# A change to a kernel

A Trainium2 kernel in Tile for eight cores. Each change is traced through the code before it is run; then its result is given, and at the end why.

## The inputs

From the reference program:

~~~python
kernel_name = 'mk_prb_d1_jaxref_r4_6e888b'
~~~

The reference program's inputs, by name, type and shape, before any split over the cores:

~~~text
L0_attn_x: bfloat16 [8, 1024, 256]
L0_attn_Wq: bfloat16 [256, 256]
L0_attn_bq: bfloat16 [256]
L0_attn_Wk: bfloat16 [256, 256]
L0_attn_bk: bfloat16 [256]
L0_attn_Wv: bfloat16 [256, 256]
L0_attn_bv: bfloat16 [256]
L0_attn_Wo: bfloat16 [256, 256]
L0_attn_bo: bfloat16 [256]
L0_ffn_Wg: bfloat16 [256, 8]
L0_ffn_W1: bfloat16 [8, 256, 352]
L0_ffn_W2: bfloat16 [8, 256, 352]
L0_ffn_W3: bfloat16 [8, 352, 256]
L0_ffn_Ws1: bfloat16 [256, 704]
L0_ffn_Ws2: bfloat16 [256, 704]
L0_ffn_Ws3: bfloat16 [704, 256]
~~~

## The kernel

This version passes the check below.

~~~python
import numpy as np
import ml_dtypes
import concourse.bass as bass
import concourse.tile as tile
from concourse import mybir
from concourse.libnrt import PhysicalAddress, get_dma_mask_from_physical, logical_to_physical_core_id
F32 = mybir.dt.float32
BF16 = mybir.dt.bfloat16
I32 = mybir.dt.int32
U32 = mybir.dt.uint32
U16 = mybir.dt.uint16
AF = mybir.ActivationFunctionType
OP = mybir.AluOpType
AX = mybir.AxisListType
EN = mybir.EngineType
NB = 8
WIN = 2
NK = WIN * 128
SHIFT = 60.0
KEYUP = 30.0
CAP = 336
NT = 3
ROWS = 128 * NT
SLOTS = 8 * ROWS
CHUNKS = ((6, 8), (4, 6), (2, 4), (0, 1), (1, 2))
NOSYNC = mybir.DependencyInfo(mybir.DependencyClass.NoSync, mybir.DependencyReason.DATA)
def input_shard_spec():
    return {"L0_attn_x": (("core_a", "core_b", "hbm"), None, None)}
def _consts(nc):
    bf = ml_dtypes.bfloat16
    c = {}
    c["ident"] = np.eye(128, dtype=np.float32)
    c["utri"] = np.triu(np.ones((128, 128), np.float32), 1)
    c["i8"] = np.broadcast_to(np.arange(8), (128, NB, 8))
    c["it24"] = np.broadcast_to(np.arange(8 * NT), (128, 8 * NT))
    c["it128"] = np.broadcast_to(np.arange(128), (128, 128))
    c["blk"] = np.broadcast_to(np.tile(np.arange(NB), 2), (128, 2 * NB))
    p = np.arange(128)
    c["cols"] = np.stack([p, 0.25 * (p // 16 % 2 == 0), 0.25 * (p // 16 % 2 == 1)], 1)
    slope = 2.0 ** (-np.arange(16) / 16.0)
    rel = (1024 - NK + p[:, None] + 128 * np.arange(WIN)[None, :]) - 1023.0
    c["ebias"] = np.exp(rel[:, :, None] * slope + KEYUP).astype(np.float32).astype(bf)
    c["hsel"] = p[:, None] // 16 == np.arange(8)[None, :]
    c["lastb"] = np.broadcast_to((slope.reshape(2, 8, 1) * np.arange(-7, 1)).astype(bf).astype(np.float32), (128, 2, 8, 8))
    cols, at = {}, 0
    parts = []
    for k, v in c.items():
        v2 = np.asarray(v, np.float32).reshape(128, -1)
        cols[k] = (at, v2.shape[1])
        at += v2.shape[1]
        parts.append(v2)
    tab = np.concatenate(parts, 1)
    tab = np.pad(tab, ((0, 0), (0, -tab.shape[1] % 16))).astype(bf)
    rel_d = nc.inline_tensor(np.concatenate([np.arange(1024) - 1023.0, slope]).astype(np.float32).reshape(1, 1040), name="c_rel")
    return nc.inline_tensor(tab, name="c_tab"), tab.shape[1], cols, rel_d
def kernel(tc, ins, outs):
    nc = tc.nc
    w = {k.split("_")[-1]: v for k, v in ins.items()}
    with (
        tc.sbuf_pool(name="big", bufs=1) as big,
        tc.sbuf_pool(name="work", bufs=3) as work,
    ):
        osb = big.tile([128, NB, 256], BF16, name="osb")
        with tc.manual_schedule():
            with tc.psum_pool(name="psa", bufs=1) as ps:
                S = _front(tc, nc, w, big, work, ps, _consts(nc))
            with tc.psum_pool(name="psb", bufs=1, reuse_waits="tile") as ps:
                _experts(tc, nc, big, work, ps, S)
            with tc.psum_pool(name="psc", bufs=1, reuse_waits="tile") as ps:
                _tail(tc, nc, big, work, ps, osb, S)
        with tc.sbuf_pool(name="rv", bufs=1) as rv:
            _gather(tc, nc, outs[0], rv, osb)
class _State:
    pass
class _Guard:
    def __init__(self, nc, big, work, S, hsel, lastb, ident, ones, ov):
        self.nc, self.big, self.work, self.S = nc, big, work, S
        self.hsel, self.lastb, self.ident, self.ones, self.ov = hsel, lastb, ident, ones, ov
    def last_keys(self):
        V, S = self.nc.vector, self.S
        self.kl = self.big.tile([128, 2, 8, 8], BF16, name="kl")
        self.kt = self.big.tile([128, 2, 8], BF16, name="klt")
        for o in range(2):
            V.tensor_tensor(out=self.kt[:, o], in0=S.kT[:, 2 * o, NK - 8:], in1=S.kT[:, 2 * o + 1, NK - 8:], op=OP.add)
        for o in range(2):
            V.tensor_tensor(out=self.kl[:, o], in0=self.hsel.unsqueeze(2).to_broadcast([128, 8, 8]), in1=self.kt[:, o].unsqueeze(1).to_broadcast([128, 8, 8]), op=OP.mult)
        self.lb = self.big.tile([128, NB, 2, 8], F32, name="lb")
    def lower(self, o, alloc):
        V, T, S = self.nc.vector, self.nc.tensor, self.S
        p = alloc((128, 512), F32, "plb")
        pv = p.rearrange("p (b x) -> p b x", b=NB)
        for b in range(NB):
            T.matmul(pv[:, b], S.qT[:, o, b * 128:(b + 1) * 128], self.kl[:, o].rearrange("p h k -> p (h k)"), start=True, stop=True)
        s = self.work.tile([128, NB, 64], F32, name="lbs", bufs=1)
        V.tensor_tensor(out=s[:], in0=pv, in1=self.lastb[:, o].unsqueeze(1).to_broadcast([128, NB, 64]), op=OP.add)
        V.tensor_reduce(out=self.lb[:, :, o], in_=s[:].rearrange("p b (h k) -> p b h k", k=8), axis=AX.X, op=OP.max)
    def norms(self, a, alloc):
        V, T, S = self.nc.vector, self.nc.tensor, self.S
        p = alloc((128, 128), F32, "pn").rearrange("p (b h) -> p b h", b=NB)
        for b in range(NB):
            for o in range(2):
                T.matmul(p[:, b, 8 * o:8 * o + 8], S.sq[a][:, o, b * 128:(b + 1) * 128], self.hsel, start=True, stop=True)
        if a == 0:
            self.qn = self.big.tile([128, NB, 16], F32, name="qn")
            V.tensor_tensor(out=self.qn[:], in0=p, in1=self.km[:].unsqueeze(1).to_broadcast([128, NB, 16]), op=OP.mult)
            return
        kmx = self.big.tile([128, 16], F32, name="kmx")
        V.tensor_reduce(out=kmx[:], in_=p.rearrange("p b h -> p h b"), axis=AX.X, op=OP.max)
        self.kmb = self.big.tile([128, 16], BF16, name="kmb")
        V.tensor_scalar_mul(self.kmb[:], kmx[:], 1.02 / 16)
    def key_norm1(self, alloc):
        V, T = self.nc.vector, self.nc.tensor
        pt = alloc((128, 64), F32, "pkt").bitcast(BF16)[0:16, :]
        T.transpose(pt, self.kmb[:], self.ident)
        kc = self.big.tile([16, 1], F32, name="kc")
        V.tensor_reduce(out=kc[:], in_=pt, axis=AX.X, op=OP.max)
        self.dgk = self.big.tile([16, 16], BF16, name="dgk")
        V.tensor_scalar_mul(self.dgk[:], self.ident[0:16, 0:16], kc[:])
    def key_norm2(self, alloc):
        V, T = self.nc.vector, self.nc.tensor
        pk = alloc((128, 16), F32, "pkm")
        T.matmul(pk, self.ones[0:16, :], self.dgk[:], start=True, stop=True)
        self.km = self.big.tile([128, 16], F32, name="km")
        V.tensor_copy(out=self.km[:], in_=pk)
    def verdict1(self):
        V = self.nc.vector
        t = self.lb[:].rearrange("p b o h -> p b (o h)")
        V.tensor_scalar(out=t, in0=t, scalar1=106.0, scalar2=112.0, op0=OP.add, op1=OP.min)
        t2 = self.big.tile([128, NB, 16], F32, name="t2")
        self.c = self.big.tile([128, 4], F32, name="okc")
        V.tensor_tensor(out=t2[:], in0=t, in1=t, op=OP.mult)
        V.tensor_reduce(out=self.c[:, 1:2], in_=t, axis=AX.XY, op=OP.min)
        V.tensor_tensor(out=t2[:], in0=t2[:], in1=self.qn[:], op=OP.subtract)
        V.tensor_reduce(out=self.c[:, 2:3], in_=self.ov[:], axis=AX.XY, op=OP.max)
        V.tensor_reduce(out=self.c[:, 0:1], in_=t2[:], axis=AX.XY, op=OP.min)
    def verdict2(self):
        V, c = self.nc.vector, self.c
        self.ok = self.big.tile([128, 1], BF16, name="ok")
        V.tensor_scalar(out=c[:, 3:4], in0=c[:, 0:1], scalar1=0.0, scalar2=None, op0=OP.is_ge)
        V.scalar_tensor_tensor(out=c[:, 3:4], in0=c[:, 1:2], scalar=90.0, in1=c[:, 3:4], op0=OP.is_ge, op1=OP.mult)
        V.scalar_tensor_tensor(out=self.ok[:], in0=c[:, 2:3], scalar=0.5, in1=c[:, 3:4], op0=OP.is_lt, op1=OP.mult)
    def verdict3(self, alloc):
        V, T = self.nc.vector, self.nc.tensor
        p = alloc((128, 1), F32, "pok")
        T.matmul(p[0:1, :], self.ok[:], self.ones[:, 0:1], start=True, stop=True)
        ff = self.big.tile([1, 1], F32, name="ff")
        V.tensor_scalar(out=ff[:], in0=p[0:1, :], scalar1=127.5, scalar2=None, op0=OP.is_lt)
        self.flag = self.big.tile([1, 1], I32, name="flag")
        V.tensor_copy(out=self.flag[:], in_=ff[:])
class _Attention:
    def __init__(self, nc, big, work, ps, S, o, bufs, halves=()):
        self.nc, self.work, self.ps, self.S, self.o, self.bufs, self.halves = nc, work, ps, S, o, bufs, halves
        self.units = [(qt, r, jj) for qt in (3, 2, 1, 0) for r in range(2) for jj in range(2)]
        self.sc, self.pt, self.av = {}, {}, {}
    def score(self, u):
        if u >= len(self.units):
            return
        T, S, o = self.nc.tensor, self.S, self.o
        qt, r, jj = self.units[u]
        self.sc[u] = self.ps.tile([128, 2, WIN, 256], F32, name="sc", tag="d", bufs=self.bufs)
        for wi in range(WIN):
            for j2 in range(2):
                rows = slice(64 * jj + 32 * j2, 64 * jj + 32 * j2 + 32)
                T.matmul(self.sc[u][:, j2, wi], S.kT[rows, 2 * o + r, wi * 128:(wi + 1) * 128], S.qT[rows, o, qt * 256:(qt + 1) * 256], start=True, stop=True, tile_position=(rows.start, 0))
    def exp(self, u):
        if u >= len(self.units):
            return
        self.pt[u] = self.work.tile([128, 2, WIN, 256], BF16, name="pt", bufs=5)
        self.nc.scalar.activation(out=self.pt[u][:], in_=self.sc[u][:], func=AF.Exp, bias=self.S.nshift[:, 0:1])
    def weigh(self, u):
        T, S, o = self.nc.tensor, self.S, self.o
        qt, r, jj = self.units[u]
        if jj == 0:
            return
        nh = 2 if qt in self.halves else 1
        if r == 0:
            self.av[qt] = self.ps.tile([128, nh, 2, 256 // nh], F32, name="av", tag="av")
        for wi in range(WIN):
            for j in range(4):
                T.matmul(self.av[qt][32 * j:32 * j + 32, :, r], S.vp[:, wi, 8 * o + 2 * j + r, :], self.pt[u - 1 + j // 2][:, j % 2, wi].rearrange("p (h q) -> p h q", h=nh), start=(wi == 0), stop=(wi == WIN - 1), tile_position=(0, 32 * j))
        if r == 1:
            self.post(qt, nh)
    def post(self, qt, nh):
        V, nb, hs = self.nc.vector, 8 // nh, range(nh)
        t = [self.work.tile([128, 2, nb, 32], F32, name="avt", bufs=2) for h in hs]
        rz = [self.work.tile([128, 2, nb], F32, name="rz", bufs=2) for h in hs]
        u = [self.work.tile([128, nb, 2, 16], BF16, name="un", bufs=2) for h in hs]
        for h in hs:
            V.transpose(out=t[h][:].rearrange("p r b i -> p (r b i)"), in_=self.av[qt][:, h].rearrange("p r q -> p (r q)"))
        for h in hs:
            V.reciprocal(out=rz[h][:], in_=t[h][:, :, :, 16])
        for h in hs:
            V.tensor_tensor(out=u[h][:].rearrange("p b r d -> p r b d"), in0=t[h][:, :, :, 0:16], in1=rz[h][:].unsqueeze(3).to_broadcast([128, 2, nb, 16]), op=OP.mult)
        for h in hs:
            at = qt * 256 + h * 32 * nb
            V.transpose(out=self.S.aT[:, self.o, at:at + 32 * nb], in_=u[h][:].rearrange("p b r d -> p (b r d)"))
    def begin(self):
        self.score(0)
        self.exp(0)
        self.score(1)
    def run(self, gaps, after=None):
        n = len(self.units)
        gaps = list(gaps)
        def gap():
            if gaps:
                for f in gaps.pop(0):
                    f()
        for u in range(n):
            self.exp(u + 1)
            gap()
            self.score(u + 2)
            self.weigh(u)
            if after and u % 4 == 3:
                after(self.units[u][0])
        while gaps:
            gap()
    def score_pair(self, p):
        if 2 * p >= len(self.units):
            return
        T, S, o = self.nc.tensor, self.S, self.o
        qt, r, _ = self.units[2 * p]
        for u in (2 * p, 2 * p + 1):
            self.sc[u] = self.ps.tile([128, 2, WIN, 256], F32, name="sc", tag="d", bufs=self.bufs)
        for wi in range(WIN):
            for j in range(4):
                rows = slice(32 * j, 32 * j + 32)
                T.matmul(self.sc[2 * p + j // 2][:, j % 2, wi], S.kT[rows, 2 * o + r, wi * 128:(wi + 1) * 128], S.qT[rows, o, qt * 256:(qt + 1) * 256], start=True, stop=True, tile_position=(32 * j, 0))
    def run_pairs(self, gaps, last):
        self.score_pair(0)
        for p, (before, mid, behind) in enumerate(gaps):
            self.exp(2 * p)
            self.exp(2 * p + 1)
            for f in before:
                f()
            self.score_pair(p + 1)
            for f in mid:
                f()
            self.weigh(2 * p + 1)
            for f in behind:
                f()
        last()
def _front(tc, nc, w, big, work, ps, cd):
    V, A, G, T = nc.vector, nc.scalar, nc.gpsimd, nc.tensor
    tab_d, ntab, cols, rel_d = cd
    S = _State()
    S.rel_d = rel_d
    def pf(shape=(128, 512), dt=F32, name="pf"):
        return ps.tile(list(shape), dt, name=name, tag="f", bufs=3)
    def small(shape, name, dt=F32):
        return big.tile(list(shape), dt, name=name)
    PAIRS = (3, 2, 0, 1)
    x_sb = big.tile([128, NB, 256], BF16, name="x_sb")
    xv = w["x"][0].rearrange("(b p) c -> p b c", p=128)
    for i in PAIRS:
        nc.sync.dma_start(out=x_sb[:, 2 * i:2 * i + 2, :], in_=xv[:, 2 * i:2 * i + 2, :])
    tab = big.tile([128, ntab], BF16, name="tab")
    A.dma_start(out=tab[:], in_=tab_d[:, :])
    wg = big.tile([128, 2, 8], BF16, name="wg")
    A.dma_start(out=wg[:], in_=w["Wg"].rearrange("(c p) d -> p c d", p=128))
    def tcol(n):
        return tab[:, cols[n][0]:cols[n][0] + cols[n][1]]
    ident, utri, it24, it128, blk = [tcol(n) for n in ("ident", "utri", "it24", "it128", "blk")]
    i8 = tcol("i8").rearrange("p (b e) -> p b e", e=8)
    ebias = tcol("ebias").rearrange("p (w h) -> p w h", h=16)
    wraw = big.tile([128, 3, 2, 256], BF16, name="wraw")
    for i in (1, 0, 2):
        nc.sync.dma_start(out=wraw[:, i], in_=w[("Wq", "Wk", "Wv")[i]].rearrange("(c p) d -> p c d", p=128))
    ws = big.tile([128, 2, 2, 704], BF16, name="ws")
    for i in range(2):
        nc.sync.dma_start(out=ws[:, i], in_=w["Ws%d" % (i + 1)].rearrange("(c p) h -> p c h", p=128))
    w3 = big.tile([128, 8, 3, 256], BF16, name="w3")
    ws3 = big.tile([128, 6, 256], BF16, name="ws3")
    G.memset(w3[0:32, :, 2, :], 0.0)
    G.memset(ws3[0:64, 5, :], 0.0)
    bias = big.tile([4, 128], BF16, name="bias")
    G.dma_start(out=bias[0:2, :], in_=w["bq"].rearrange("(o p) -> o p", p=128))
    G.dma_start(out=bias[2:4, :], in_=w["bv"].rearrange("(o p) -> o p", p=128))
    bo = big.tile([1, 256], BF16, name="bo")
    G.dma_start(out=bo[:], in_=w["bo"].rearrange("(a d) -> a d", a=1))
    mhalf = big.tile([128, NB], F32, name="mhalf")
    V.memset(mhalf[:], -0.5)
    S.nshift = big.tile([128, 2], F32, name="nshift")
    V.memset(S.nshift[:], -SHIFT)
    S.one = big.tile([128, 1], F32, name="one")
    V.memset(S.one[:], 1.0)
    ones = big.tile([128, 128], BF16, name="ones")
    V.memset(ones[:], 1.0)
    junk = big.tile([128, 512], BF16, name="junk")
    V.memset(junk[:], 0.0)
    ue = S.ue = big.tile([128, 6, ROWS], BF16, name="ue")
    V.memset(ue[:, :, CAP:], 0.0)
    def warm(n):
        p = pf((128, 512), F32, "warm")
        for _ in range(n):
            T.matmul(p[:], junk[:, 0:128], junk[:], start=True, stop=True)
    xnd = nc.dram_tensor("xnd", [1024, 256], BF16)
    st = small([128, NB, 6], "st")
    mv = small([128, NB, 2], "mv")
    rstd = small([128, NB], "rstd")
    xn = big.tile([128, NB, 256], BF16, name="xn")
    xT = big.tile([128, 2, 1024], BF16, name="xT", tag="xa")
    xnT = big.tile([128, 2, 1024], BF16, name="xnT")
    col = small([128, 3], "col")
    bc = small([128, 4], "bc")
    def stats(i):
        for b in (2 * i, 2 * i + 1):
            V.bn_stats(out=st[:, b, :], in_=x_sb[:, b, :])
        for b in (2 * i, 2 * i + 1):
            V.bn_aggr(out=mv[:, b, :], in_=st[:, b, :])
        sl = slice(2 * i, 2 * i + 2)
        V.tensor_scalar_add(rstd[:, sl], mv[:, sl, 1], 1e-5)
        G.tensor_tensor(out=rstd[:, sl], in0=rstd[:, sl], in1=mhalf[:, sl], op=OP.pow)
    def norm(i, eng):
        sl = slice(2 * i, 2 * i + 2)
        for b in (2 * i, 2 * i + 1):
            eng.tensor_scalar(out=xn[:, b, :], in0=x_sb[:, b, :], scalar1=mv[:, b, 0:1], scalar2=rstd[:, b:b + 1], op0=OP.subtract, op1=OP.mult)
        nc.sync.dma_start(out=xnd[256 * i:256 * i + 256, :].rearrange("(b p) c -> p b c", p=128), in_=xn[:, sl])
    def flip(src, dst, i, eng=A):
        p = pf((128, 2, 256), BF16, "tp")
        for b in range(2):
            for c in range(2):
                T.transpose(p[:, c, b * 128:(b + 1) * 128], src[:, 2 * i + b, c * 128:(c + 1) * 128], ident)
        (A.copy if eng is A else V.tensor_copy)(out=dst[:, :, i * 256:(i + 1) * 256], in_=p[:])
    k0 = 1024 - NK
    qT = S.qT = big.tile([128, 2, 1024], BF16, name="qT")
    kT = S.kT = big.tile([128, 4, NK], BF16, name="kT")
    vp = S.vp = big.tile([128, WIN, 16, 32], BF16, name="vp")
    pqs = {}
    def qproj(o, h, alloc=pf):
        p = alloc((128, 512), F32, "pq")
        for c in range(2):
            T.matmul(p[:], wraw[:, 0, c, o * 128:(o + 1) * 128], xnT[:, c, h * 512:(h + 1) * 512], start=(c == 0), stop=(c == 1))
        pqs[o, h] = p
    def qout(o, h, eng):
        dst, p = qT[:, o, h * 512:(h + 1) * 512], pqs[o, h]
        if eng is A:
            A.activation(out=dst, in_=p[:], func=AF.Identity, bias=bc[:, o:o + 1])
        else:
            V.tensor_scalar_add(dst, p[:], bc[:, o:o + 1])
    S.sq = [None, big.tile([128, 2, 1024], BF16, name="sqk")]
    def kproj(o, h, alloc=pf):
        p = alloc((128, 512), F32, "pk")
        for c in range(2):
            T.matmul(p[:], wraw[:, 1, c, o * 128:(o + 1) * 128], xnT[:, c, h * 512:(h + 1) * 512], start=(c == 0), stop=(c == 1))
        pqs["k", o, h] = p
    def ksq(o, h):
        A.activation(out=S.sq[1][:, o, h * 512:(h + 1) * 512], in_=pqs["k", o, h][:], func=AF.Square)
    def kout(o, r, eng):
        p = pqs["k", o, 1][:, 512 - NK:]
        if eng is A:
            A.activation(out=kT[:, 2 * o + r, :], in_=p, func=AF.Copy, scale=col[:, 1 + r:2 + r])
        else:
            V.tensor_scalar_mul(kT[:, 2 * o + r, :], p, col[:, 1 + r:2 + r])
    def vproj():
        p = pf((128, 2, 256), F32, "pv")
        for wi in range(WIN):
            for c in range(2):
                T.matmul(p[:, wi], xnT[:, c, k0 + wi * 128:k0 + (wi + 1) * 128], wraw[:, 2, c], start=(c == 0), stop=(c == 1))
        pqs["v"] = p
    def vout(wi):
        V.tensor_tensor(out=vp[:, wi, :, 0:16], in0=pqs["v"][:, wi].rearrange("p (h d) -> p h d", d=16), in1=ebias[:, wi].unsqueeze(2).to_broadcast([128, 16, 16]), op=OP.mult)
    def load12(i):
        nc.sync.dma_start(out=w12[:, i], in_=w["W%d" % (i + 1)].rearrange("e (c p) h -> p e c h", p=128))
    w12 = big.tile([128, 2, 8, 2, 352], BF16, name="w12")
    B3 = [128, NB, 8]
    csum = small([128, 8], "csum")
    lg, t8, t82 = small(B3, "lg"), small(B3, "t8"), small(B3, "t82")
    warm(5)
    for i in PAIRS:
        flip(x_sb, xT, i)
    stats(3)
    V.tensor_copy(out=col[:], in_=tcol("cols"))
    stats(2)
    norm(3, V)
    pbt = pf((128, 4), BF16, "pb")
    T.transpose(pbt[:], bias[:], ident[0:4, 0:4])
    warm(1)
    flip(xn, xnT, 3)
    warm(2)
    stats(0)
    norm(2, V)
    V.tensor_copy(out=bc[:], in_=pbt[:])
    flip(xn, xnT, 2)
    kproj(0, 1)
    stats(1)
    kout(0, 0, V)
    kout(0, 1, V)
    qproj(0, 1)
    qout(0, 1, A)
    V.tensor_copy(out=S.sq[1][:, 0, 512:], in_=pqs["k", 0, 1][:])
    pr = pf((128, 9, 8), F32, "pr")
    for c in range(2):
        T.matmul(pr[:, 8], ones[:], wg[:, c], start=(c == 0), stop=(c == 1))
    for b in range(NB):
        for c in range(2):
            T.matmul(pr[:, b], xT[:, c, b * 128:(b + 1) * 128], wg[:, c], start=(c == 0), stop=(c == 1))
    att = _Attention(nc, big, work, ps, S, 0, 2)
    att.begin()
    vproj()
    V.tensor_copy(out=csum[:], in_=pr[:, 8])
    for wi in range(WIN):
        G.tensor_copy(out=vp[:, wi, :, 16:32], in_=ebias[:, wi].unsqueeze(2).to_broadcast([128, 16, 16]))
    load12(0)
    norm(0, G)
    norm(1, G)
    G.tensor_tensor(out=S.sq[1][:, 0, 512:], in0=S.sq[1][:, 0, 512:], in1=S.sq[1][:, 0, 512:], op=OP.mult)
    load12(1)
    wo = big.tile([128, 2, 256], BF16, name="wo")
    idc = S.idc = big.tile([128, 128], BF16, name="idc")
    G.tensor_copy(out=idc[:], in_=ident)
    for k in range(2):
        nc.sync.dma_start(out=w3[:, :, k, :], in_=w["W3"][:, 128 * k:128 * k + 128].rearrange("e p c -> p e c"))
    nc.sync.dma_start(out=w3[32:128, :, 2, :], in_=w["W3"][:, 256:352].rearrange("e p c -> p e c"))
    nc.sync.dma_start(out=ws3[:, 0:5, :], in_=w["Ws3"][0:640, :].rearrange("(k p) c -> p k c", p=128))
    nc.sync.dma_start(out=ws3[64:128, 5, :], in_=w["Ws3"][640:704, :])
    nc.sync.dma_start(out=wo[:], in_=w["Wo"].rearrange("(o p) c -> p o c", p=128))
    V.tensor_tensor(out=t8[:], in0=csum[:].unsqueeze(1).to_broadcast(B3), in1=mv[:, :, 0].unsqueeze(2).to_broadcast(B3), op=OP.mult)
    V.tensor_tensor(out=lg[:], in0=pr[:, 0:8], in1=t8[:], op=OP.subtract)
    top = small(B3, "top")
    idx = small(B3, "idx", U32)
    for b in range(NB):
        V.max(out=top[:, b], in_=lg[:, b])
    vout(0)
    vout(1)
    for b in range(NB):
        V.max_index(out=idx[:, b], in_max=top[:, b], in_values=lg[:, b])
    P2 = [128, 2, NB]
    idf = small(P2, "idf")
    V.tensor_copy(out=idf[:], in_=idx[:, :, 0:2].rearrange("p b k -> p k b"))
    m = small([128, 2, NB, 8], "m")
    for k in range(2):
        V.tensor_tensor(out=m[:, k], in0=i8, in1=idf[:, k].unsqueeze(2).to_broadcast(B3), op=OP.is_equal)
    mb = small([128, NB * 8], "mb", BF16)
    V.tensor_tensor(out=mb[:].rearrange("p (b e) -> p b e", e=8), in0=m[:, 0], in1=m[:, 1], op=OP.add)
    pos, q, ov, sp, st_, slot = [small(P2, n) for n in ("pos", "q", "ov", "sp", "st_", "slot")]
    sloti = S.sloti = small(P2, "sloti", I32)
    nt = 8 * NT
    oht = big.tile([128, 2 * NB, nt], BF16, name="oht")
    ohp = big.tile([128, 2 * NB, 128], BF16, name="ohp", tag="oh")
    tr = big.tile([128, 2 * NB, 2, nt], BF16, name="tr")
    spb, stb = small([128, 2 * NB], "spb", BF16), small([128, 2 * NB], "stb", BF16)
    tokf, toki = small([128, nt], "tokf"), small([128, nt], "toki", I32)
    xgs = S.xgs = big.tile([128, nt, 256], BF16, name="xgs")
    def dispatch1():
        pp = pf((128, NB * 8), F32, "pp")
        T.matmul(pp[:], utri, mb[:], start=True, stop=False)
        for s in range(1, NB):
            T.matmul(pp[:, 8 * s:], ones[:], mb[:, 0:64 - 8 * s], start=False, stop=(s == NB - 1))
        for k in range(2):
            V.tensor_tensor(out=(t8, t82)[k][:], in0=pp[:].rearrange("p (b e) -> p b e", e=8), in1=m[:, k], op=OP.mult)
        for k in range(2):
            V.reduce_sum(out=pos[:, k], in_=(t8, t82)[k][:], axis=AX.X)
        V.tensor_scalar(out=q[:], in0=pos[:], scalar1=127.5, scalar2=None, op0=OP.is_gt)
        V.tensor_scalar(out=ov[:], in0=pos[:], scalar1=float(CAP) - 0.5, scalar2=None, op0=OP.is_gt)
        V.scalar_tensor_tensor(out=q[:], in0=pos[:], scalar=255.5, in1=q[:], op0=OP.is_gt, op1=OP.add)
        V.scalar_tensor_tensor(out=spb[:].rearrange("p (k b) -> p k b", k=2), in0=q[:], scalar=-128.0, in1=pos[:], op0=OP.mult, op1=OP.add)
        V.scalar_tensor_tensor(out=st_[:], in0=idf[:], scalar=float(NT), in1=q[:], op0=OP.mult, op1=OP.add)
        V.scalar_tensor_tensor(out=stb[:].rearrange("p (k b) -> p k b", k=2), in0=ov[:], scalar=-128.0, in1=st_[:], op0=OP.mult, op1=OP.add)
    def dispatch1b(k):
        V.tensor_tensor(out=ohp[:, 8 * k:8 * k + 8], in0=it128.unsqueeze(1).to_broadcast([128, NB, 128]), in1=spb[:, 8 * k:8 * k + 8].unsqueeze(2).to_broadcast([128, NB, 128]), op=OP.is_equal)
    def dispatch1c():
        V.tensor_tensor(out=oht[:], in0=it24.unsqueeze(1).to_broadcast([128, 2 * NB, nt]), in1=stb[:].unsqueeze(2).to_broadcast([128, 2 * NB, nt]), op=OP.is_equal)
        V.tensor_tensor(out=tr[:, :, 0], in0=oht[:], in1=blk.unsqueeze(2).to_broadcast([128, 2 * NB, nt]), op=OP.mult)
        V.tensor_scalar_mul(tr[:, :, 1], oht[:], col[:, 0:1])
    def dispatch2():
        pt_ = pf((128, 2, nt), F32, "ptok")
        for i in range(2 * NB):
            T.matmul(pt_[:].rearrange("p a t -> p (a t)"), ohp[:, i], tr[:, i].rearrange("p a t -> p (a t)"), start=(i == 0), stop=(i == 2 * NB - 1))
        V.tensor_scalar_mul(tokf[:], pt_[:, 0], 128.0)
        V.tensor_tensor(out=toki[:], in0=tokf[:], in1=pt_[:, 1], op=OP.add)
        for t in range(nt):
            G.indirect_dma_start(out=xgs[:, t], out_offset=None, in_=xnd[:, :], in_offset=bass.IndirectOffsetOnAxis(ap=toki[:, t:t + 1], axis=0))
    pg = S.pg = small([128, 2, NB], "pg")
    dl = small([128, NB], "dl")
    def gates1():
        V.tensor_tensor(out=dl[:], in0=top[:, :, 1], in1=top[:, :, 0], op=OP.subtract)
        V.tensor_tensor(out=dl[:], in0=dl[:], in1=rstd[:], op=OP.mult)
    def gates1b():
        A.activation(out=pg[:, 1], in_=dl[:], func=AF.Exp)
    def gates2():
        V.tensor_scalar_add(dl[:], pg[:, 1], 1.0)
        V.reciprocal(out=pg[:, 0], in_=dl[:])
        V.tensor_tensor(out=pg[:, 1], in0=pg[:, 1], in1=pg[:, 0], op=OP.mult)
        V.scalar_tensor_tensor(out=slot[:], in0=idf[:], scalar=float(ROWS), in1=pos[:], op0=OP.mult, op1=OP.add)
        V.tensor_scalar_min(slot[:], slot[:], float(SLOTS - 1))
        V.tensor_copy(out=sloti[:], in_=slot[:])
    tg = big.tile([128, 2 * NB, 2, nt], BF16, name="tg", tag="tr")
    hl = big.tile([128, 2, 2 * NB], BF16, name="hl")
    gs = S.gs = small([128, nt], "gs")
    def gates3():
        p2 = pg[:].rearrange("p k b -> p (k b)")
        V.tensor_copy(out=hl[:, 0], in_=p2)
        V.tensor_tensor(out=hl[:, 1], in0=p2, in1=hl[:, 0], op=OP.subtract)
        for i in range(2):
            V.tensor_tensor(out=tg[:, :, i], in0=oht[:], in1=hl[:, i].unsqueeze(2).to_broadcast([128, 2 * NB, nt]), op=OP.mult)
    def gates4(alloc):
        p = alloc((128, 2 * nt), F32, "pgs")
        for i in range(2 * NB):
            T.matmul(p, ohp[:, i], tg[:, i].rearrange("p a t -> p (a t)"), start=(i == 0), stop=(i == 2 * NB - 1))
        V.tensor_copy(out=gs[:], in_=p[:, 0:nt])
        V.tensor_tensor(out=gs[:], in0=gs[:], in1=p[:, nt:], op=OP.add)
    hh = S.hh = big.tile([128, 6, 2, 512], BF16, name="hh", tag="hy")
    def half_h(i, eng=V):
        k, which = i // 2, i % 2
        a = min(128 * k, 576)
        p = pf((128, 512), F32, "ph")
        for c in range(2):
            T.matmul(p[:], ws[:, which, c, a:a + 128], xnT[:, c, 512:1024], start=(c == 0), stop=(c == 1))
        (A.copy if eng is A else V.tensor_copy)(out=hh[:, k, which], in_=p[:])
    bvr = big.tile([128, 2, 128], BF16, name="bvr")
    def residual1():
        for o in range(2):
            V.tensor_copy(out=bvr[:, o], in_=bc[:, 2 + o:3 + o].to_broadcast([128, 128]))
    def residual2(alloc):
        p = alloc((128, 256), F32, "pc")
        for o in range(2):
            T.matmul(p[:], bvr[:, o], wo[:, o], start=(o == 0), stop=False)
        T.matmul(p[:], ones[0:1, :], bo[:], start=False, stop=True)
        cvec = small([128, 256], "cvec")
        V.tensor_copy(out=cvec[:], in_=p[:])
        xb = S.xb = big.tile([128, NB, 256], F32, name="xb")
        G.tensor_tensor(out=xb[:], in0=x_sb[:], in1=cvec[:].unsqueeze(1).to_broadcast([128, NB, 256]), op=OP.add)
    def square_q():
        sq = S.sq[0] = big.tile([128, 2, 1024], BF16, name="sqq", tag="oh")
        for o in range(2):
            G.tensor_tensor(out=sq[:, o], in0=qT[:, o], in1=qT[:, o], op=OP.mult)
    S.aT = big.tile([128, 2, 1024], BF16, name="aT", tag="xa")
    hhs = [lambda i=i: half_h(i, A if i in (2, 4, 5, 8, 11) else V) for i in range(12)]
    gaps = [
        [hhs[0], hhs[1]],
        [hhs[2]],
        [dispatch1, lambda: flip(xn, xnT, 0)],
        [lambda: flip(xn, xnT, 1), hhs[3]],
        [lambda: dispatch1b(0), lambda: qproj(0, 0), lambda: qout(0, 0, A)],
        [lambda: dispatch1b(1), hhs[4]],
        [dispatch1c, hhs[5]], [hhs[6]], [dispatch2, gates1, hhs[7]], [hhs[8]], [hhs[9], gates1b], [hhs[10]], [hhs[11]],
        [gates2], [lambda: gflip(0)], [],
    ]
    def gflip(e):
        S.xgTs[e] = _expert_tokens(T, V.tensor_copy, work, pf((128, 2, CAP), BF16, "tg"), S, e)
    def later(e, k, alloc):
        tasks = {
            (0, 1): [gates3, lambda: kproj(1, 1, alloc), lambda: kout(1, 0, A), lambda: kout(1, 1, A), lambda: ksq(1, 1)],
            (0, 2): [lambda: kproj(0, 0, alloc), lambda: ksq(0, 0)],
            (1, 0): [lambda: gates4(alloc), lambda: kproj(1, 0, alloc), lambda: ksq(1, 0)],
            (1, 1): [lambda: qproj(1, 1, alloc), lambda: qout(1, 1, A), guard.last_keys],
            (1, 2): [lambda: qproj(1, 0, alloc), lambda: qout(1, 0, V)],
            (2, 0): [square_q],
            (2, 1): [lambda: guard.lower(0, alloc)],
            (2, 2): [lambda: guard.norms(1, alloc)],
            (3, 0): [residual1],
            (3, 1): [lambda: guard.key_norm1(alloc)],
            (3, 2): [lambda: residual2(alloc)],
            (4, 0): [lambda: guard.key_norm2(alloc)],
            (4, 1): [lambda: guard.lower(1, alloc)],
            (4, 2): [lambda: guard.norms(0, alloc)],
            (5, 1): [guard.verdict1],
            (5, 2): [guard.verdict2],
            (7, 0): [lambda: guard.verdict3(alloc)],
        }
        for f in tasks.get((e, k), []):
            f()
    guard = S.guard = _Guard(nc, big, work, S, tcol("hsel"), tcol("lastb").rearrange("p (o x) -> p o x", o=2), ident, ones, ov)
    S.later = later
    S.ident, S.xgTs = ident, {}
    S.wraw, S.col, S.m = wraw, col, m
    att.run(gaps)
    S.ident, S.ws, S.ws3, S.w12, S.w3, S.wo, S.xnT = ident, ws, ws3, w12, w3, wo, xnT
    return S
def _expert_tokens(T, eng, work, p, S, e):
    for t in range(NT):
        n = min(128, CAP - 128 * t)
        for c in range(2):
            T.transpose(p[:, c, t * 128:t * 128 + n], S.xgs[0:n, e * NT + t, c * 128:(c + 1) * 128], S.ident[0:n, 0:n])
    x = work.tile([128, 2, CAP], BF16, name="xgT", bufs=3)
    eng(out=x[:], in_=p[:])
    return x
def _experts(tc, nc, big, work, ps, S):
    V, A, G, T = nc.vector, nc.scalar, nc.gpsimd, nc.tensor
    def ph(name="ph"):
        return ps.tile([128, 512], F32, name=name, tag="h", bufs=5)
    def py(shape=(128, 512), dt=F32, name="py"):
        return ps.tile(list(shape), dt, name=name, tag="y", bufs=3)
    S.yt = nc.dram_tensor("yt", [SLOTS, 256], BF16)
    ue = S.ue
    xgTs, yes = S.xgTs, {}
    def flip(e):
        if e >= 8:
            return
        p = ps.tile([128, 2, CAP], BF16, name="tg", tag="h", bufs=5) if e in (2, 3, 4, 5) else py((128, 2, CAP), BF16, "tg")
        xgTs[e] = _expert_tokens(T, A.copy, work, p, S, e)
    def products(lhs1, lhs2, rhs, n):
        p1, p2 = ph(), ph()
        for p, lhs in ((p1, lhs1), (p2, lhs2)):
            for c in range(2):
                T.matmul(p[:, 0:n], lhs(c), rhs(c), start=(c == 0), stop=(c == 1))
        return p1, p2
    def gate(p1, p2, n, u):
        s = work.tile([128, 512], BF16, name="s", bufs=3)
        A.activation(out=s[:, 0:n], in_=p1, func=AF.Silu)
        V.tensor_tensor(out=u, in0=s[:, 0:n], in1=p2, op=OP.mult)
    S.us = big.tile([128, 2, 6, 512], BF16, name="us")
    def down(e, t):
        if e < 0:
            return
        if t == 0:
            yes[e] = work.tile([128, NT, 256], BF16, name="ye", bufs=3)
        y = py((128, 256), F32, "y")
        for k in range(3):
            T.matmul(y[:], ue[:, 3 * (e % 2) + k, t * 128:(t + 1) * 128], S.w3[:, e, k], start=(k == 0), stop=(k == 2))
        g = S.gs[:, e * NT + t:e * NT + t + 1]
        if t == 1:
            A.activation(out=yes[e][:, t], in_=y[:], func=AF.Copy, scale=g)
        else:
            V.tensor_scalar_mul(yes[e][:, t], y[:], g)
        if t == NT - 1:
            nc.sync.dma_start(out=S.yt[e * ROWS:(e + 1) * ROWS, :].rearrange("(t p) c -> p t c", p=128), in_=yes[e][:])
    A.activation(out=S.nshift[:, 1:2], in_=S.nshift[:, 0:1], func=AF.Silu)
    early = py((128, 2, CAP), BF16, "tg")
    for e in range(8):
        for k in range(3):
            S.later(e, k, lambda shape, dt, name: ph(name)[:, 0:shape[1]])
            a = (0, 128, 224)[k]
            p1, p2 = products(lambda c: S.w12[:, 0, e, c, a:a + 128], lambda c: S.w12[:, 1, e, c, a:a + 128], lambda c: xgTs[e][:, c, :], CAP)
            gate(p1[:, 0:CAP], p2[:, 0:CAP], CAP, ue[:, 3 * (e % 2) + k, 0:CAP])
            down(e - 1, k)
            if e == 0 and k == 0:
                xgTs[1] = _expert_tokens(T, A.copy, work, early, S, 1)
        flip(e + 2)
        if e < 6:
            gate(S.hh[:, e, 0], S.hh[:, e, 1], 512, S.us[:, 1, e])
    prods = {}
    def shared(k):
        a = min(128 * k, 576)
        prods[k] = products(lambda c: S.ws[:, 0, c, a:a + 128], lambda c: S.ws[:, 1, c, a:a + 128], lambda c: S.xnT[:, c, 0:512], 512)
    def shared_gate(k):
        p1, p2 = prods[k]
        if k < 4:
            return gate(p1[:], p2[:], 512, S.us[:, 0, k])
        if k == 4:
            A.activation(out=S.nshift[:, 1:2], in_=S.nshift[:, 0:1], func=AF.Exp)
        t = work.tile([128, 512], BF16, name="s", bufs=3)
        A.activation(out=t[:], in_=p1[:], func=AF.Tanh, scale=0.5)
        h = work.tile([128, 512], F32, name="avt", bufs=2)
        V.scalar_tensor_tensor(out=h[:], in0=t[:], scalar=1.0, in1=p1[:], op0=OP.add, op1=OP.mult)
        V.scalar_tensor_tensor(out=S.us[:, 0, k], in0=h[:], scalar=0.5, in1=p2[:], op0=OP.mult, op1=OP.mult)
    shared(0)
    for t in range(NT):
        down(7, t)
    ysl = S.ysl = big.tile([128, NB, 2, 256], BF16, name="ysl", tag="hy")
    for b in (6, 7, 4, 5, 2, 3, 0, 1):
        for k in range(2):
            G.indirect_dma_start(out=ysl[:, b, k], out_offset=None, in_=S.yt[:, :], in_offset=bass.IndirectOffsetOnAxis(ap=S.sloti[:, k, b:b + 1], axis=0))
    flag = nc.values_load(S.guard.flag[0:1, 0:1], min_val=0, max_val=1)
    shared(1)
    shared_gate(0)
    with tc.If(flag > 0):
        with tc.sbuf_pool(name="fb", bufs=1) as fb:
            _robust(tc, nc, fb, py, S)
    for k in range(2, 6):
        shared(k)
        shared_gate(k - 1)
    shared_gate(5)
def _robust(tc, nc, fb, py, S):
    V, A, G, T = nc.vector, nc.scalar, nc.gpsimd, nc.tensor
    rel = fb.tile([128, 1040], F32, name="rel")
    nc.sync.dma_start(out=rel[:], in_=S.rel_d[:, :].to_broadcast([128, 1040]))
    hs = fb.tile([128, 8], F32, name="hs")
    V.tensor_scalar_mul(hs[:], S.guard.hsel, 0.25)
    vf = fb.tile([128, NB, 256], BF16, name="vf")
    ao = fb.tile([128, NB, 256], BF16, name="ao")
    km = fb.tile([128, 1024], BF16, name="kmask")
    def at(t, *i):
        t = t[(slice(None),) + tuple(bass.ds(j, 1) for j in i)]
        return t.rearrange("p %s c -> p (%s c)" % (("a b"[:2 * len(i) - 1],) * 2))
    with tc.For_i(0, NB) as b:
        p = py((128, 256), F32, "pvf")
        for c in range(2):
            T.matmul(p[:], S.xnT[:, c, bass.ds(b * 128, 128)], S.wraw[:, 2, c], start=(c == 0), stop=(c == 1))
        A.copy(out=at(vf, b), in_=p[:])
    with tc.For_i(0, 2) as o:
        kf = fb.tile([128, 1024], BF16, name="kf")
        for h in range(2):
            p = py(name="pkf")
            for c in range(2):
                T.matmul(p[:], S.wraw[:, 1, c, bass.ds(o * 128, 128)], S.xnT[:, c, h * 512:(h + 1) * 512], start=(c == 0), stop=(c == 1))
            A.copy(out=kf[:, h * 512:(h + 1) * 512], in_=p[:])
        with tc.For_i(0, 8) as hl:
            V.tensor_scalar_mul(km[:], kf[:], hs[:, bass.ds(hl, 1)])
            hc = bass.ds(hl * 16 + o * 128, 16)
            with tc.For_i(0, NB) as b:
                s = fb.tile([128, 1024], F32, name="sf", bufs=1)
                for k in range(2):
                    p = py(name="psf")
                    T.matmul(p[:], at(S.qT[:, :, bass.ds(b * 128, 128)], o), km[:, k * 512:(k + 1) * 512], start=True, stop=True)
                    sl = slice(k * 512, (k + 1) * 512)
                    V.scalar_tensor_tensor(out=s[:, sl], in0=rel[:, sl], scalar=rel[:, bass.ds(hl + o * 8 + 1024, 1)], in1=p[:], op0=OP.mult, op1=OP.add)
                st = fb.tile([128, 3], F32, name="stf", bufs=2)
                V.reduce_max(out=st[:, 0:1], in_=s[:], axis=AX.X)
                V.tensor_scalar_mul(st[:, 1:2], st[:, 0:1], -1.0)
                pr = fb.tile([128, 1024], BF16, name="prf", bufs=1)
                A.activation(out=pr[:], in_=s[:], func=AF.Exp, bias=st[:, 1:2])
                V.reduce_sum(out=st[:, 0:1], in_=pr[:], axis=AX.X)
                V.reciprocal(out=st[:, 2:3], in_=st[:, 0:1])
                pt = py((128, 8, 128), BF16, "ptf")
                for k in range(NB):
                    T.transpose(pt[:, k], pr[:, k * 128:(k + 1) * 128], S.ident)
                prT = fb.tile([128, 8, 128], BF16, name="prT", bufs=1)
                A.copy(out=prT[:], in_=pt[:])
                po = py((128, 16), F32, "pof")
                for k in range(NB):
                    T.matmul(po[:], prT[:, k], vf[:, k, hc], start=(k == 0), stop=(k == NB - 1))
                V.tensor_scalar_mul(at(ao[:, :, hc], b), po[:], st[:, 2:3])
    with tc.For_i(0, NB) as b:
        pt = py((128, 2, 128), BF16, "ptf")
        aob = at(ao, b)
        for c in range(2):
            T.transpose(pt[:, c], aob[:, c * 128:(c + 1) * 128], S.ident)
        aoT = fb.tile([128, 2, 128], BF16, name="aoT", bufs=1)
        A.copy(out=aoT[:], in_=pt[:])
        p = py((128, 256), F32, "pwf")
        for c in range(2):
            T.matmul(p[:], aoT[:, c], S.wo[:, c], start=(c == 0), stop=(c == 1))
        xb = at(S.xb, b)
        V.tensor_tensor(out=xb, in0=p[:], in1=xb, op=OP.add)
    gate = fb.tile([128, 2, NB, 8], F32, name="gatef")
    for k in range(2):
        V.tensor_tensor(out=gate[:, k], in0=S.m[:, k], in1=S.pg[:, k].unsqueeze(2).to_broadcast([128, NB, 8]), op=OP.mult)
    V.tensor_tensor(out=gate[:, 0], in0=gate[:, 0], in1=gate[:, 1], op=OP.add)
    with tc.For_i(0, 2) as h:
        with tc.For_i(0, 8) as e:
            u = fb.tile([128, 3, 512], BF16, name="uf", bufs=1)
            for k in range(3):
                a = (0, 128, 224)[k]
                p1, p2 = py(), py()
                for i, p in ((0, p1), (1, p2)):
                    for c in range(2):
                        T.matmul(p[:], at(S.w12[:, i, :, c, a:a + 128], e), S.xnT[:, c, bass.ds(h * 512, 512)], start=(c == 0), stop=(c == 1))
                A.activation(out=u[:, k], in_=p1[:], func=AF.Silu)
                V.tensor_tensor(out=u[:, k], in0=u[:, k], in1=p2[:], op=OP.mult)
            for i in range(4):
                p = py((128, 256), F32, "pyf")
                for k in range(3):
                    T.matmul(p[:], u[:, k, i * 128:(i + 1) * 128], at(S.w3[:, :, k], e), start=(k == 0), stop=(k == 2))
                xb = at(S.xb, h * 4 + i)
                V.scalar_tensor_tensor(out=xb, in0=p[:], scalar=gate[:, 0, bass.ds(h * 4 + i, 1), bass.ds(e, 1)].rearrange("p a b -> p (a b)"), in1=xb, op0=OP.mult, op1=OP.add)
    V.memset(S.idc[:], 0.0)
    V.memset(S.one[:], 0.0)
    V.memset(S.wo[:], 0.0)
    V.memset(S.qT[:, 1], 0.0)
    V.memset(S.aT[:, 0], 0.0)
def _tail(tc, nc, big, work, ps, osb, S):
    V, A, G, T = nc.vector, nc.scalar, nc.gpsimd, nc.tensor
    ysl = S.ysl
    bases, accs = {}, {}
    def base_a(b):
        qt = b // 2
        if qt == 0:
            if b == 0:
                bases[0] = ps.tile([128, 2, 512], F32, name="base", tag="d", bufs=3)[:, :, 0:256]
        elif b % 2 == 0:
            bases[qt] = ps.tile([128, 2, 256], F32, name="base", tag="f", bufs=1)
        y = bases[qt][:, b % 2]
        for k in range(6):
            T.matmul(y, S.us[:, b // 4, k, (b % 4) * 128:(b % 4 + 1) * 128], S.ws3[:, k], start=(k == 0 and (b % 2 == 0 or qt == 0)), stop=False)
        T.matmul(y, S.aT[:, 0, b * 128:(b + 1) * 128], S.wo[:, 0], start=False, stop=False)
    def routed(b):
        for k in range(2):
            T.matmul(bases[b // 2][:, b % 2], S.idc[:], ysl[:, b, k], start=False, stop=False)
    def routed_sum(qt, ks=(0, 1)):
        sl = slice(2 * qt, 2 * qt + 2)
        for k in ks:
            V.scalar_tensor_tensor(out=S.xb[:, sl], in0=ysl[:, sl, k], scalar=S.one[:, 0:1], in1=S.xb[:, sl], op0=OP.mult, op1=OP.add)
    def fin(qt, n=1):
        if qt == 3:
            for b in (6, 7):
                routed(b)
        for b in (2 * qt, 2 * qt + 1):
            T.matmul(bases[qt][:, b % 2], S.aT[:, 1, b * 128:(b + 1) * 128], S.wo[:, 1], start=False, stop=(b % 2 == 1 or n == 2))
        for i in range(n):
            lo, hi = 2 * i // n, 2 * (i + 1) // n
            sl = slice(2 * qt + lo, 2 * qt + hi)
            V.tensor_tensor(out=osb[:, sl], in0=bases[qt][:, lo:hi], in1=S.xb[:, sl], op=OP.add)
    def B(b):
        return lambda: base_a(b)
    def F(qt):
        return lambda: fin(qt)
    def R(qt, ks=(0, 1)):
        return lambda: routed_sum(qt, ks)
    gaps = [([B(6)], [], []), ([B(7)], [], []), ([R(2)], [], []), ([F(3)], [], []), ([B(4), R(1)], [B(5)], []),
            ([F(2)], [], [B(2)]), ([R(0, (0,))], [B(3), F(1)], [R(0, (1,))]), ([], [], [B(0), B(1)])]
    _Attention(nc, big, work, ps, S, 1, 3, halves=(0,)).run_pairs(gaps, lambda: fin(0, 2))
def _gather(tc, nc, out, big, osb):
    recv = big.tile([128, 7, NB, 256], BF16, name="recv")
    ov = out.rearrange("r (b p) c -> r p b c", p=128)
    with tc.collective(replica_groups=[list(range(8))], shared_outs=[recv[:]], sems=len(CHUNKS)) as cc:
        for arm in tc.SwitchCoreId([EN.Pool, EN.SP], n=256):
            rank = arm.logical % 8
            base = arm.logical - rank
            phys = [logical_to_physical_core_id(base + r, arm.node_id_4, trn_type="TRN2") for r in range(8)]
            masks = [get_dma_mask_from_physical(phys[r], phys[0]) for r in range(8)]
            if rank == 0:
                cc.wait_entry_barrier(synchronizes=[recv[:]])
                for q, (lo, hi) in enumerate(CHUNKS):
                    nc.sync.dma_start(out=ov[0][:, lo:hi], in_=osb[:, lo:hi])
                    cc.wait_inc(cc.sems[q], sum(bin(m).count("1") for m in masks[1:]), acquire=[recv[:, :, lo:hi]])
                    for b in range(lo, hi):
                        nc.sync.dma_start(out=out[1:8, b * 128:(b + 1) * 128, :].rearrange("r p c -> p r c"), in_=recv[:, :, b])
            else:
                dst = PhysicalAddress.from_phys(phys[0], node_id=arm.node_id_4)
                for q, (lo, hi) in enumerate(CHUNKS):
                    cc.remote_dma(recv[:, rank - 1, lo:hi], osb[:, lo:hi], remote_sem=cc.sems[q], pid=dst.pnc, routing_id=dst.rid, dma_engine_mask=masks[rank])
~~~

## The check

Each version is built for the chip and then run in the instruction-level simulator with its race detector on. The run must end, and the outputs must be finite and agree with the reference within bounds. A version can fail by a data race, a semaphore race, a deadlock, NaN or inf, wrong values, a read of memory that it has not written, or a refusal by the build. The simulator fills memory that was never written with NaN and refuses most reads of bytes that still belong to an earlier tile. Tile gives a tile its slot at its first write; tiles of one tag take their slots in the order in which the code first writes them, while other ready work may be reordered; a deadlock over slots is found when the kernel is built.

## Change 1, to the kernel above

~~~diff
--- before.py
+++ after.py
@@ -642,8 +642,8 @@
         t = work.tile([128, 512], BF16, name="s", bufs=3)
         A.activation(out=t[:], in_=p1[:], func=AF.Tanh, scale=0.5)
         h = work.tile([128, 512], F32, name="avt", bufs=2)
-        V.scalar_tensor_tensor(out=h[:], in0=t[:], scalar=1.0, in1=p1[:], op0=OP.add, op1=OP.mult)
-        V.scalar_tensor_tensor(out=S.us[:, 0, k], in0=h[:], scalar=0.5, in1=p2[:], op0=OP.mult, op1=OP.mult)
+        V.scalar_tensor_tensor(out=h[:], in0=p1[:], scalar=0.5, in1=p2[:], op0=OP.mult, op1=OP.mult)
+        V.scalar_tensor_tensor(out=S.us[:, 0, k], in0=t[:], scalar=1.0, in1=h[:], op0=OP.add, op1=OP.mult)
     shared(0)
     for t in range(NT):
         down(7, t)
~~~

### Trace

1. The diff has one hunk, inside `shared_gate`, on the path for k = 4 and 5.
   - The first vector instruction becomes h = (p1 * 0.5) * p2. Before, it was h = (t + 1) * p1.
   - The second becomes us = (t + 1) * h. Before, it was us = (h * 0.5) * p2.
   - Touched: p1 and p2 (PSUM, tag "h", bufs 5), `t` (tag "s", bufs 3), `h` (tag "avt", bufs 2) and `S.us[:, 0, k]`. Tags, shapes and indices stay.

2. Is the algebra equal? The old form is ((t+1)*p1*0.5)*p2 and the new one is (t+1)*(0.5*p1*p2). With t = tanh(p1/2), both give silu(p1)*p2. `h` is F32 in both, so only fp32 rounding order differs. The values agree, provided each operand is read correctly.

3. Which trips reach these lines? `for k in range(2, 6): shared(k); shared_gate(k - 1)` calls the gate with k = 1, 2, 3, 4, and the final `shared_gate(5)` follows. With `if k < 4: return gate(...)`, k = 1 to 3 leave early. The changed lines run for k = 4 and k = 5. The `_robust` branch does not call `shared_gate`, so both trips run whatever the flag is.

4. Slots and first writes. `t` is first written by the Tanh, then `h` by the first vector instruction, in that order both before and after. `h` is [128, 512] F32, 2048 bytes, unchanged. `h` has one writer and one reader, and the reader comes after it in the code. The slot order of "s" and "avt" does not move.

5. Does moving the `p1` read create a bank conflict? Previously the first vector instruction read `t`, so it came after the Tanh had finished with `p1`. Now `A.activation(out=t[:], in_=p1[:], ...)` and the new `in0=p1[:]` have no data edge between them. Both read a full 2 KiB bank on 128 partitions, and two engines reading one bank at once do collide on the chip. Tile, however, serializes any same-bank pair of two engines within a tensor, reads included. These lines sit in no critical section, so the vector read is made to wait for the Tanh. That ordering survives by the bank tracking instead of by `t`.

6. Release of p1 and p2. The last reader of `p2` moves one vector instruction earlier, and the last reader of `p1` is still the first vector instruction. The `reuse_waits="tile"` pool hands a slot on after all its accessors. k = 4 and k = 5 use four of the five "h" slots, as before, so no cycle over slots appears.

7. Operand memories of the first new instruction. `products` begins `p1, p2 = ph(), ph()`, and `ph` is `ps.tile([128, 512], F32, ..., tag="h", bufs=5)` in the pool opened by `tc.psum_pool(name="psb", ...)`. `prods[k]` hands both on unchanged. So in0 is PSUM and in1 is PSUM, each a full tensor [128, 512]. The scalar 0.5 is an immediate and plays no part.

8. Is that allowed? The Trainium skill's PSUM page says that a VectorE instruction takes at most one tensor input from PSUM, and that the chip reads a second one as zeros without an error. The page's exceptions are pointer scalars and certain match pairs; `scalar_tensor_tensor` is neither. The old lines kept the rule: `in0=t, in1=p1`, then `in0=h, in1=p2`, each with one PSUM tensor. `gate` keeps it with `in0=s, in1=p2`. `gates4` first copies `p[:, 0:nt]` to `gs` and then adds `p[:, nt:]`. The new instruction breaks the rule on every schedule.

9. Operands of the second new instruction: `t` is BF16 in SBUF, `h` is F32 in SBUF, and the output is BF16 in SBUF. All start at partition 0, so the two-quadrant hazard does not arise. This one is legal.

10. What would follow if the instruction were let through? Modelled as the chip behaves, in1 = 0 gives h = 0 and `S.us[:, 0, 4]` = `S.us[:, 0, 5]` = 0. `base_a` for b = 0 to 3 would then lose hidden rows 512 to 703 of the 704 in the shared expert, for tokens 0 to 511. That would be finite and wrong.

11. Weighing. Slots, ordering and algebra close. The one fault is the pair of PSUM tensor inputs, which is certain and visible from the operands when the instruction is built. A refusal by the build is forecast first. Wrong values from the zeroed operand is the second possibility if no build check exists, since the printed lines do not show that check.

Verdict before the run: the build refuses it (chance of passing: 6 in 100).

### Result

The version was refused by the build.

~~~text
AssertionError: scalar_tensor_tensor: in0 and in1 cannot both be in PSUM; an instruction reads at most one non-scalar input from PSUM (copy one to SBUF first)
~~~

## Trying a fix

Step 8 found this fault, and step 7 its operands. The message's in0 and in1 are `p1[:]` and `p2[:]` of the first changed line, both PSUM tiles from `ph`. One of them has to reach SBUF first; `h`, already F32 and [128, 512], can hold `p1`.

~~~diff
--- before.py
+++ after.py
@@ -643,5 +643,6 @@
         A.activation(out=t[:], in_=p1[:], func=AF.Tanh, scale=0.5)
         h = work.tile([128, 512], F32, name="avt", bufs=2)
-        V.scalar_tensor_tensor(out=h[:], in0=p1[:], scalar=0.5, in1=p2[:], op0=OP.mult, op1=OP.mult)
+        V.tensor_copy(out=h[:], in_=p1[:])
+        V.scalar_tensor_tensor(out=h[:], in0=h[:], scalar=0.5, in1=p2[:], op0=OP.mult, op1=OP.mult)
         V.scalar_tensor_tensor(out=S.us[:, 0, k], in0=t[:], scalar=1.0, in1=h[:], op0=OP.add, op1=OP.mult)
     shared(0)
~~~

The product now reads `h` from SBUF and `p2` from PSUM, so the refusal goes. The value stays (t + 1) * 0.5 * p1 * p2, with an F32 intermediate. No tile or slot is added. `h` is overwritten element for element in place, and Tile orders copy, product and last read. Two trips gain one vector instruction each. A fault hidden behind the refusal is the small remaining risk. Chance of passing: 95 in 100.

The patched version passed the check.

The run confirms that one copy into `h` ends the refusal and that the regrouped product stays within the bounds; the patched version was not run on a chip. The patch cures the fault and keeps the product of `p1` and `p2` ahead of the factor from `t`. It gives up the form with two vector instructions: k = 4 and k = 5 now take three each. No other printed line needs the same repair.

## Why change 1 failed

The rule that decides the case is that one vector instruction reads at most one non-scalar input from PSUM. The build enforces it, and the Trainium skill's PSUM page states the same limit for VectorE. Before the change, `t` and then `h`, both work-pool tiles in SBUF, stood beside the one PSUM input of each instruction.

On a chip. The build refuses this version, so no program exists and nothing reaches a chip.

The trace in hindsight. Step 8 decided it, resting on step 7's tracing of both operands to `ps.tile` in "psb".

Recounted: the gate order 1, 2, 3, 4 and then 5, after the earlier `shared_gate(0)`; four live "h" tiles out of five while products 4 and 5 coexist; 2048 bytes for `h`; hidden rows 512 to 703 and tokens 0 to 511 in step 10. All hold.

The refusal settles the doubt left in step 11, whether a build check exists: it does. The build stopped before the algebra of step 2 and the slots of step 6 could be run. The patched version, with the same regrouping and the same tiles, passed, which fits both steps. In it the vector read of `p1` that step 5 orders behind the Tanh is the copy's.

To carry over. When a change regroups a product across vector instructions, list the memory of every tensor input of each new instruction, tracing helper results such as `products` back to their pool. A vector instruction may take only one non-scalar input from PSUM, even where the algebra is equal.
